# A change to a kernel

A Trainium2 kernel in raw Bass. Each change is traced through the code before it is run; then its result is given, and at the end why.

## The inputs

From the reference program:

~~~python
kernel_name = 'mk_adj_ffn_d1_adj_r2_495cfe'
_drawn_inputs = setup_inputs
def setup_inputs(seed: int=0):
    np.random.seed(seed)
    _w = jnp.asarray
    def _rec_inputs():
        import jax
        import jax.numpy as jnp
        _gk = jax.random.key(seed)
        x = 4.136e-05 + 0.9999 * jax.random.normal(jax.random.fold_in(_gk, 1), (2048, 256), jnp.float32)
        _a = jax.random.bernoulli(jax.random.fold_in(_gk, 2), 0.00195312, (2048, 2048))
        _a = jnp.logical_or(_a, jnp.swapaxes(_a, -1, -2))
        _af = _a.astype(jnp.float32)
        adj = _af
        return (x, adj)
    x, adj = _rec_inputs()
    def _L0_gnn_setup():
        import jax, jax.numpy as jnp
        import numpy as np
        N = 8192
        D_IN = 256
        D_OUT = 256
        AVG_DEG = 32.0
        key = jax.random.key(seed)
        k1, k2, k3, k4 = jax.random.split(key, 4)
        p = AVG_DEG / N
        adjacency = (jax.random.uniform(k1, (N, N)) < p).astype(jnp.float32)
        adjacency = jnp.maximum(adjacency, adjacency.T)
        node_degree = jnp.sum(adjacency, axis=1, keepdims=True) + 1.0
        x = jax.random.normal(k2, (N, D_IN), dtype=jnp.float32)
        W = jax.random.normal(k3, (D_IN, D_OUT), dtype=jnp.float32) * (1.0 / np.sqrt(D_IN))
        b = jax.random.normal(k4, (D_OUT,), dtype=jnp.float32) * 0.01
        return {'x': x, 'adjacency': adjacency, 'node_degree': node_degree, 'W': W, 'b': b}
    _L0_gnn_all = _L0_gnn_setup()
    _L0_gnn_in = {k: v for k, v in _L0_gnn_all.items() if k in ('W', 'b')}
    del _L0_gnn_all
    def _L0_ffn_setup():
        import jax, jax.numpy as jnp
        import numpy as np
        E = 8
        K = 1
        D = 256
        I = 1024
        B, T = (2, 1024)
        key = jax.random.key(seed)
        ks = jax.random.split(key, 7)
        s = 0.02
        x = jax.random.normal(ks[0], (B, T, D), jnp.float32)
        gate_w = jax.random.normal(ks[1], (E, D), jnp.float32) * s
        w1 = jax.random.normal(ks[2], (E, I, D), jnp.float32) * s
        w2 = jax.random.normal(ks[3], (E, D, I), jnp.float32) * s
        w3 = jax.random.normal(ks[4], (E, I, D), jnp.float32) * s
        sw1 = jax.random.normal(ks[5], (I, D), jnp.float32) * s
        sw2 = jax.random.normal(ks[6], (D, I), jnp.float32) * s
        return {'x': x, 'gate_w': gate_w, 'w1': w1, 'w2': w2, 'w3': w3, 'sw1': sw1, 'sw2': sw2}
    _L0_ffn_all = _L0_ffn_setup()
    _L0_ffn_in = {k: v for k, v in _L0_ffn_all.items() if k in ('gate_w', 'w1', 'w2', 'w3', 'sw1', 'sw2')}
    del _L0_ffn_all
    return {'x': x, 'adj': adj, 'L0_gnn_W': _L0_gnn_in['W'], 'L0_gnn_b': _L0_gnn_in['b'], 'L0_ffn_gate_w': _L0_ffn_in['gate_w'], 'L0_ffn_w1': _L0_ffn_in['w1'], 'L0_ffn_w2': _L0_ffn_in['w2'], 'L0_ffn_w3': _L0_ffn_in['w3'], 'L0_ffn_sw1': _L0_ffn_in['sw1'], 'L0_ffn_sw2': _L0_ffn_in['sw2']}
def setup_inputs(seed=0):
    import zlib
    import numpy as np
    out = dict(_drawn_inputs(seed))
    spreads = {}
    factors = {'L0_gnn_b': 8.0}
    for name, (base, spread) in spreads.items():
        noise = np.random.default_rng([zlib.crc32(name.encode()), seed]).standard_normal(out[name].shape)
        drawn = base * np.exp(spread * noise) if base else spread * noise
        out[name] = jnp.asarray(drawn.astype(out[name].dtype))
    for name, factor in factors.items():
        out[name] = (out[name] * factor).astype(out[name].dtype)
    return out
~~~

## The kernel

This version passes the check below. Parts that the changes do not touch are left out, as marked.

~~~python
from contextlib import ExitStack
import concourse.bass as bass
from concourse import mybir
F32 = mybir.dt.float32
F32R = mybir.dt.float32r
BF16 = mybir.dt.bfloat16
I32 = mybir.dt.int32
U32 = mybir.dt.uint32
ALU = mybir.AluOpType
ACT = mybir.ActivationFunctionType
AX_X = mybir.AxisListType.X
P = 128
BANK = 512
EPS = 1e-5
def gnn_moe(nc, x_in, adj_t, w_in, b_in, gate_t, experts, sw1_t, sw2_t, out):
    N, D = out.shape
    E = gate_t.shape[1]
    I = sw1_t.shape[1]
    NT = N // P
    KD = D // P
    NI = I // P
    QT = BANK // P
    NQ = NT // QT
    CJ = 2
    NC = NT // CJ
    RAW = 4
    TURN = NT - 4
    AR = 4
    HALF = 2 * P
    NB = 2 * NQ * NI
    STEPS = NT + E - 1
    WCOL = experts.shape[2]
    W2AT = 2 * KD * I
    EC = 12
    ECW = WCOL // EC
    ER = 4
    EP = [0, W2AT // 4, W2AT, WCOL]
    EUP = W2AT // ECW
    IH = I // BANK
    assert KD == 2 and IH == 2 and NT == NQ * QT and RAW % 2 == 0 and NC % RAW == 0
    ROW = D + 2
    REGION = N + P
    SPARE = E * REGION
    sorted_x = nc.dram_tensor("sorted_x", (SPARE + P, ROW), F32, kind="Internal").ap()
    XR = 4
    base = (nc.sbuf_base + 31) // 32 * 32
    top = [base]
    size = {F32: 4, F32R: 4, BF16: 2, I32: 4, U32: 4}
    def place(name, shape, dtype, at=None):
        n = size[dtype]
        for k in shape[1:]:
            n *= k
        n = (n + 31) // 32 * 32
        where = top if at is None else at
        t = nc.alloc_sbuf_tensor_at(name, shape, dtype, offset=where[0])
        where[0] += n
        assert where[0] <= nc.sbuf_usable_end, (name, where[0])
        return t
    resid = place("resid", [P, NT, D], F32)
    y_at = [top[0]]
    rows = place("rows", [P, NT, ROW], F32)
    norm = rows[:, :, 0:D]
    xfT_hi = place("xfT_hi", [P, 2, KD, BANK], F32R)
    xfT_lo = place("xfT_lo", [P, 2, KD, BANK], F32R)
    y_rows = place("y_rows", [P, STEPS, D], F32, y_at)
    assert y_at[0] <= top[0]
    gel = place("gel", [P, 2, HALF], F32)
    gel_hi = place("gel_hi", [P, 2, HALF], F32R)
    gel_lo = place("gel_lo", [P, 2, HALF], F32R)
    xs = place("xs", [P, XR, ROW], F32)
    pad_row = place("pad_row", [P, ROW], F32)
    xsT_hi = place("xsT_hi", [P, KD, P], F32R)
    xsT_lo = place("xsT_lo", [P, KD, P], F32R)
    ident = place("ident", [P, P], F32)
    ident_r = place("ident_r", [P, P], F32R)
    ones = place("ones", [P, P], BF16)
    before = place("before", [P, P], BF16)
    gate_r = place("gate_r", [P, KD, 2 * E], F32R)
    gate_out = place("gate_out", [P, BANK], F32)
    gate_raw = place("gate_raw", [P, KD, E], F32)
    e_less = place("e_less", [P, NT, E], F32)
    k128 = place("k128", [P, E, NT], F32)
    s_iota = place("s_iota", [P, STEPS, E], F32)
    upto = place("upto", [P, E, E], F32)
    eps = place("eps", [P, 1], F32)
    stats = place("stats", [P, QT, 6], F32)
    mv = place("mv", [P, QT, 2], F32)
    rstd = place("rstd", [P, QT], F32)
    std = place("std", [P, QT], F32)
    shift = place("shift", [P, QT], F32)
    deg = place("deg", [P, QT], F32)
    dinv2 = place("dinv2", [P, QT], F32)
    logit = place("logit", [P, NT, E], F32)
    top1 = place("top1", [P, QT], F32)
    choice = place("choice", [P, QT], F32)
    hot = place("hot", [P, QT, E], F32)
    hot_b = place("hot_b", [P, NT, E], BF16)
    r_a = place("r_a", [P, QT, E], F32)
    rank_base = place("rank_base", [P, E], F32)
    first_row = place("first_row", [P, E], F32)
    counts = place("counts", [P, E], F32)
    gap = place("gap", [P, E], F32)
    weight = place("weight", [P, 3, QT], F32)
    tiles = place("tiles", [P, E], F32)
    ends = place("ends", [P, E], F32)
    r_e = place("r_e", [P, E, NT], F32)
    r_s = place("r_s", [P, STEPS, E], F32)
    pos_f = place("pos_f", [P, QT], F32)
    fill_row = place("fill_row", [P, E], I32)
    step_row = place("step_row", [P, STEPS], I32)
    step_at = place("step_at", [P, STEPS], F32)
    pos = place("pos", [P, NT], U32)
    step_f = place("step_f", [P, STEPS], F32)
    step_chunks = place("step_chunks", [P, STEPS], I32)
    step_i = place("step_i", [P, STEPS], I32)
    step_slot = place("step_slot", [P, STEPS], I32)
    end_i = place("end_i", [P, E], I32)
    table_use = place("table_use", [P, 1], F32)
    row_token = place("row_token", [P, STEPS], U32)
    sw_at = [top[0]]
    sw1_hi = place("sw1_hi", [P, KD, I], F32R)
    sw1_lo = place("sw1_lo", [P, KD, I], F32R)
    sw2_r = place("sw2_r", [P, NI, 2, D], F32R)
    sil = place("sil", [P, I], F32, sw_at)
    hid = place("hid", [P, I], F32, sw_at)
    hidT_hi = place("hidT_hi", [P, NI, P], F32R, sw_at)
    hidT_lo = place("hidT_lo", [P, NI, P], F32R, sw_at)
    eraw_more = place("eraw_more", [P, EC - ER, ECW], F32, sw_at)
    assert sw_at[0] <= top[0]
    eraw = place("eraw", [P, ER, ECW], F32)
    front = [top[0]]
    ering = place("ering", [P, 2, 2, WCOL], F32R)
    zz = place("zz", [P, NT, 2, D], F32R, front)
    araw = place("araw", [P, RAW, CJ, BANK], F32, front)
    a_hi = place("a_hi", [P, AR, BANK], F32R, front)
    a_lo = place("a_lo", [P, AR, BANK], F32R, front)
    sw1_raw = place("sw1_raw", [P, KD, I], F32, front)
    sw2_raw = place("sw2_raw", [P, NI, D], F32, front)
    w_raw = place("w_raw", [P, KD, D], F32, front)
    w_hi = place("w_hi", [P, KD, D], F32R, front)
    w_lo = place("w_lo", [P, KD, D], F32R, front)
    bias = place("bias", [P, D], F32, front)
    agg_at = [front[0]]
    xnT_hi = place("xnT_hi", [P, 2, KD, P], F32R, front)
    xnT_lo = place("xnT_lo", [P, 2, KD, P], F32R, front)
    agg = place("agg", [P, QT, D], F32, agg_at)
    count = place("count", [P, 2, CJ, BANK], BF16, front)
    assert front[0] <= top[0], (front[0], top[0])
    LAST = (NQ - 2) * 2 * NI
    EARLY_RANKS_AT, STD_AT, THIRD_RANKS_AT, XF_AT, GATE_AT, RANKS_AT = 9, 8, 9, 10, 13, 16
    LATE_TANH_AT = 16
    DVE_AT = 26
    EARLY, MORE = 4, 8
    FIRST_ROWS = 3
    STORE_FROM = 3 * EC + ER
    with ExitStack() as ctx:
        bank = [ctx.enter_context(nc.psum_tensor(f"bank{i}", [P, BANK], F32)) for i in range(8)]
        def acc(q, it):
            return bank[(4 if q % 2 else 0) + it]
        def other(q):
            return 0 if q % 2 else 4
        def xf_bank(q, b):
            return bank[other(q + 1) + b]
        def gate_bank(q):
            return bank[4 if q == NQ - 1 else other(q + 1) + 2]
        def logit_in(q):
            return bank[(4, 0, 7, 5)[q]][:, 0:QT * 2 * E]
        def rank_in(q, first, n):
            at = QT * 2 * E + first
            return bank[(4, 0, 7, 5)[q]][:, at:at + n]
        def degree_in(q):
            return bank[other(q) + (3 if q > 0 else 1)][:, 0:QT]
        def up_bank(m):
            stage = min(m // (2 * NI), NQ - 2)
            return bank[(4 if m >= (2 * NQ - 1) * NI else other(stage + 1)) + m % 2]
        def shared_bank(hq, k):
            if hq % 2:
                return acc(min(hq // 2 + 1, NQ - 1), 2 + k)
            return bank[other(min(hq // 2, NQ - 2) + 1) + 2 + k]
        def sem(name):
            return ctx.enter_context(nc.semaphore(name))
        x_first = sem("x_first")
        x_loaded = [sem(f"x_loaded{g}") for g in range(NQ)]
        bias_loaded = sem("bias_loaded")
        w_loaded = sem("w_loaded")
        shared_loaded = sem("shared_loaded")
        gate_loaded = sem("gate_loaded")
        adj_loaded = [sem(f"adj_loaded{r}") for r in range(RAW)]
        consts = sem("consts")
        pool_self = sem("pool_self")
        dve_consts = sem("dve_consts")
        split_hi = sem("split_hi")
        split_lo = sem("split_lo")
        sw_hi_ok = sem("sw_hi_ok")
        sw_lo_ok = sem("sw_lo_ok")
        dve_self = sem("dve_self")
        var_ready = sem("var_ready")
        std_ready = sem("std_ready")
        scale_ready = sem("scale_ready")
        ln_ready = sem("ln_ready")
        xnT_ps = sem("xnT_ps")
        xnT_hi_ok = sem("xnT_hi_ok")
        xnT_lo_ok = sem("xnT_lo_ok")
        z_ps = sem("z_ps")
        z_hi_ok = sem("z_hi_ok")
        z_ok = sem("z_ok")
        z_copied = sem("z_copied")
        bias_added = sem("bias_added")
        adj_hi_ok = sem("adj_hi_ok")
        adj_lo_ok = sem("adj_lo_ok")
        adj_counted = sem("adj_counted")
        agg_tile = sem("agg_tile")
        agg_sum = sem("agg_sum")
        deg_ps = sem("deg_ps")
        dinv_ok = sem("dinv_ok")
        agg_copied = sem("agg_copied")
        agg_free = sem("agg_free")
        xfT_ps = sem("xfT_ps")
        xfT_hi_ok = sem("xfT_hi_ok")
        xfT_lo_ok = sem("xfT_lo_ok")
        gate_ps = sem("gate_ps")
        gate_copied = sem("gate_copied")
        logit_ps = sem("logit_ps")
        logit_ok = sem("logit_ok")
        sh_ps = sem("sh_ps")
        sh_gelu = sem("sh_gelu")
        sh_hi = sem("sh_hi")
        sh_lo = sem("sh_lo")
        sh_used = sem("sh_used")
        sh_free = sem("sh_free")
        hot_ok = sem("hot_ok")
        rank_ps = sem("rank_ps")
        rank_read = sem("rank_read")
        routed = sem("routed")
        z_top_ok = sem("z_top_ok")
        tanh_ok = sem("tanh_ok")
        pos_ok = sem("pos_ok")
        counted = sem("counted")
        scattered = sem("scattered")
        filled = sem("filled")
        ehi_first = [sem(f"ehi_first{h}") for h in range(3)]
        ehi_loaded = [sem(f"ehi_loaded{h}") for h in range(3)]
        eraw_loaded = [sem(f"eraw_loaded{s}") for s in range(EC)]
        elo_ok = sem("elo_ok")
        xs_loaded = [sem(f"xs_loaded{s}") for s in range(XR)]
        xsT_ps = sem("xsT_ps")
        xsT_hi_ok = sem("xsT_hi_ok")
        xsT_lo_ok = sem("xsT_lo_ok")
        up_ps = sem("up_ps")
        silu_ok = sem("silu_ok")
        hid_ok = sem("hid_ok")
        hidT_ps = sem("hidT_ps")
        hidT_hi_ok = sem("hidT_hi_ok")
        hidT_lo_ok = sem("hidT_lo_ok")
        steps_done = sem("steps_done")
        y_copied = sem("y_copied")
        y_ok = sem("y_ok")
        token_ok = sem("token_ok")
        x2_stored = sem("x2_stored")
        out_stored = sem("out_stored")
        def two_tiles(xfT, q, b):
            return xfT[:, q % 2, :, b * HALF:(b + 1) * HALF].rearrange("p k (t n) -> p t k n", t=2)
        def raw_at(e, c):
            slot = c % ER if isinstance(e, int) and e < 2 else c
            return slot, eraw[:, slot, :] if slot < ER else eraw_more[:, slot - ER, :]
        def raws_loaded(e, c):
            if isinstance(e, int) and e < 2:
                return (e * (EC // ER) + (c // ER + 1)) * 16
            return e * 16 + ((2 * (EC // ER) - 1) * 16 if c < ER else -16)
        def shared_piece(i, sw1, sw2):
            if i < 4:
                return sw1[:, i // 2, (i % 2) * BANK:(i % 2 + 1) * BANK]
            return sw2[:, 2 * (i - 4):2 * (i - 3)]
        def piece_bank(i):
            at = bank[(2, 3, 0, 1, 2, 3, 2, 3)[i]][:, :]
            return at if i < 4 else at.rearrange("p (a n) -> p a n", a=2)
        def xsT_in(s):
            if isinstance(s, int) and s == 0:
                return bank[1][:, 0:D]
            if isinstance(s, int) and s == 1:
                return bank[5][:, HALF:HALF + D]
            return bank[7][:, 0:D]
        block = ctx.enter_context(nc.Block())
        @block.sync
        def _(sp):
            def rows_of_x(first, last, loaded):
                sp.dma_start(resid[:, first:last, :], x_in[:, first:last, :]).then_inc(loaded, 16)
            def chunk(q, c, n):
                if n is not None:
                    sp.wait_ge(adj_lo_ok, (n - RAW + 1) * CJ)
                    sp.wait_ge(adj_counted, (n - RAW + 1) * CJ)
                src = adj_t[c * CJ * P:(c + 1) * CJ * P, bass.ds(q * BANK, BANK)]
                sp.dma_start(araw[:, c % RAW, :, :], src.rearrange("(j p) i -> p j i", p=P)
                             ).then_inc(adj_loaded[c % RAW], 16)
            rows_of_x(0, 1, x_first)
            rows_of_x(1, QT, x_loaded[0])
            rows_of_x(QT, 2 * QT, x_loaded[1])
            for c in range(NC):
                chunk(0, c, c if c >= RAW else None)
                if 1 <= c < NQ - 1:
                    rows_of_x((c + 1) * QT, (c + 2) * QT, x_loaded[c + 1])
            with sp.Fori(1, NQ) as q:
                for c in range(NC):
                    chunk(q, c, q * NC + c)
            def rows_of_out(first, last):
                sp.dma_start(out[first * P:last * P, :].rearrange("(t p) d -> p t d", p=P), resid[:, first:last, :]
                             ).then_inc(x2_stored, 16)
            sp.wait_ge(sh_free, NT // 2)
            rows_of_out(0, NT // 2)
            for e in range(E):
                for c in range(EC):
                    n = e * EC + c
                    if n == MORE:
                        sp.wait_ge(counted, 1)
                        for a in range(E):
                            row = sp.value_load(fill_row[0:1, a:a + 1], min_val=0, max_val=SPARE - P)
                            sp.dma_start(sorted_x[bass.ds(row, P), :], pad_row[:]).then_inc(filled, 16)
                    slot, to = raw_at(e, c)
                    if e == 2 and c == ER:
                        sp.wait_ge(sh_used, NB)
                    if e > 2:
                        sp.wait_ge(elo_ok, n - EC + 1)
                    elif n >= ER and slot < ER:
                        sp.wait_ge(elo_ok, n - ER + 1)
                    sp.dma_start(to, experts[e, :, c * ECW:(c + 1) * ECW]).then_inc(eraw_loaded[slot], 16)
                    if n == EC + 1:
                        sp.wait_ge(routed, 1)
                        sp.wait_ge(scattered, 16 * NT)
                        sp.wait_ge(filled, 16 * (E + 1))
                    if EC + 1 <= n < EC + 1 + FIRST_ROWS:
                        for i in range(n - EC - 1, n - EC):
                            row = sp.value_load(step_row[0:1, i:i + 1], min_val=0, max_val=SPARE)
                            sp.dma_start(xs[:, i, :], sorted_x[bass.ds(row, P), :]).then_inc(xs_loaded[i], 16)
                    if n == STORE_FROM:
                        sp.wait_ge(sh_free, 2 * 2 * NQ)
                    if STORE_FROM <= n < STORE_FROM + 3 * NT and (n - STORE_FROM) % 6 == 0:
                        t = NT // 2 + (n - STORE_FROM) // 6
                        rows_of_out(t, t + 1)
            sp.wait_ge(out_stored, 16 * STEPS)
        @block.gpsimd
        def _(pool):
            selfs = [0]
            def then_wait(ins):
                selfs[0] += 1
                ins.then_inc(pool_self, 1)
                pool.wait_ge(pool_self, selfs[0])
            then_wait(pool.memset(ident[:], 0.0))
            pool.affine_select(out=ident[:], in_=ident[:], compare_op=ALU.not_equal, fill=1.0, base=0,
                               pattern=[[-1, P]], channel_multiplier=1).then_inc(consts, 1)
            then_wait(pool.memset(pad_row[:], 0.0))
            pool.memset(pad_row[:, D:D + 1], float(2 * NT * P)).then_inc(consts, 1)
            pool.iota(rows[:, :, D:D + 1], pattern=[[P, NT], [0, 1]], base=0, channel_multiplier=1,
                      allow_small_or_imprecise_dtypes=True).then_inc(consts, 1)
            then_wait(pool.memset(ones[:], 1.0))
            pool.affine_select(out=before[:], in_=ones[:], compare_op=ALU.is_gt, fill=0.0, base=0,
                               pattern=[[1, P]], channel_multiplier=-1).then_inc(consts, 1)
            then_wait(pool.memset(upto[:], 1.0))
            pool.affine_select(out=upto[:], in_=upto[:], compare_op=ALU.is_ge, fill=0.0, base=0,
                               pattern=[[1, E], [-1, E]], channel_multiplier=0).then_inc(consts, 1)
            pool.iota(e_less[:], pattern=[[0, NT], [1, E]], base=-E, channel_multiplier=0,
                      allow_small_or_imprecise_dtypes=True).then_inc(consts, 1)
            pool.iota(k128[:], pattern=[[0, E], [P, NT]], base=0, channel_multiplier=0,
                      allow_small_or_imprecise_dtypes=True).then_inc(consts, 1)
            pool.iota(s_iota[:], pattern=[[1, STEPS], [0, E]], base=0, channel_multiplier=0,
                      allow_small_or_imprecise_dtypes=True).then_inc(consts, 1)
            for start_of in (first_row, rank_base):
                pool.iota(start_of[:], pattern=[[REGION, E]], base=0, channel_multiplier=0,
                          allow_small_or_imprecise_dtypes=True).then_inc(consts, 1)
            pool.iota(step_at[:], pattern=[[P, STEPS]], base=0, channel_multiplier=0,
                      allow_small_or_imprecise_dtypes=True).then_inc(consts, 1)
            def adj_lows(q, first, last):
                for j in range(first, last):
                    adj_low(j % (RAW * CJ), q * NT + j)
            def adj_low(u, n):
                pool.wait_ge(adj_hi_ok, n + 1)
                pool.tensor_tensor(a_lo[:, u % AR, :], araw[:, u // CJ, u % CJ, :],
                                   a_hi[:, u % AR, :].bitcast(F32), ALU.subtract).then_inc(adj_lo_ok, 1)
            def first_lows():
                for t in range(NT):
                    adj_low(t % (RAW * CJ), t)
            def shared_lows(first, n):
                if n == 0:
                    return
                def one(u, m):
                    pool.wait_ge(sh_hi, m + 1)
                    pool.tensor_tensor(gel_lo[:, u, :], gel[:, u, :], gel_hi[:, u, :].bitcast(F32),
                                       ALU.subtract).then_inc(sh_lo, 1)
                if n == 2:
                    for u in range(2):
                        one(u, first + u)
                else:
                    with pool.Fori(0, n // 2) as m:
                        for u in range(2):
                            one(u, m * 2 + (first + u))
            def expert_high(e, slot, h, loaded=ehi_loaded):
                src = experts[bass.ds(e, 1), :, :].rearrange("a p n -> (a p) n")
                pool.dma_start(ering[:, slot, 0, EP[h]:EP[h + 1]], src[:, EP[h]:EP[h + 1]]
                               ).then_inc(loaded[h], 16)
            def end_of(e):
                return pool.value_load(end_i[0:1, bass.ds(e, 1)], min_val=1, max_val=STEPS + 1)
            def low(e, slot, c, first=False):
                if c * ECW in EP:
                    h = EP.index(c * ECW)
                    if first:
                        pool.wait_ge(ehi_first[h], 16)
                    else:
                        pool.wait_ge(ehi_loaded[h], e * 16)
                raw_slot, raw = raw_at(e, c)
                pool.wait_ge(eraw_loaded[raw_slot], raws_loaded(e, c))
                pool.tensor_tensor(ering[:, slot, 1, c * ECW:(c + 1) * ECW], raw,
                                   ering[:, slot, 0, c * ECW:(c + 1) * ECW].bitcast(F32),
                                   ALU.subtract).then_inc(elo_ok, 1)
            def expert(e, slot, last=None, ahead=None, next_at=EC - 3):
                for c in range(EC):
                    static = isinstance(e, int)
                    if c == EC // 4 and last is not None:
                        pool.wait_ge(steps_done, last)
                        if static:
                            low(e, slot, c)
                        expert_high(e, slot, 2)
                        if static:
                            continue
                    if c == next_at and ahead is not None:
                        pool.wait_ge(xsT_ps, ahead)
                        if static:
                            low(e, slot, c)
                        expert_high(e + 1, 1 - slot, 0)
                        expert_high(e + 1, 1 - slot, 1)
                        if static:
                            continue
                    low(e, slot, c)
            def scatter(q, first, last):
                pool.wait_ge(pos_ok, q + 1)
                for t in range(q * QT + first, q * QT + last):
                    pool.indirect_dma_start(out=sorted_x,
                                            out_offset=bass.IndirectOffsetOnAxis(ap=pos[:, t:t + 1], axis=0),
                                            in_=rows[:, t, :], in_offset=None).then_inc(scattered, 16)
            first_lows()
            adj_lows(1, 0, AR)
            for q in range(1, NQ):
                adj_lows(q, AR, NT)
                if q >= 2:
                    scatter(q - 2, 0, QT)
                if q < NQ - 1:
                    shared_lows((q - 1) * 2 * NI, NI)
                    for j in range(AR):
                        adj_lows(q + 1, j, j + 1)
                        shared_lows((q - 1) * 2 * NI + NI + j * NI // AR, NI // AR)
            shared_lows(LAST, 2)
            pool.wait_ge(agg_sum, NQ)
            pool.wait_ge(adj_counted, NQ * NT)
            for h in range(3):
                expert_high(0, 0, h, ehi_first)
                shared_lows(LAST + 2 + 2 * h, 2)
            shared_lows(LAST + 8, 2)
            pool.wait_ge(ln_ready, 2 * NT)
            for h in range(3):
                expert_high(1, 1, h)
            for i in range(QT):
                scatter(2, i, i + 1)
                shared_lows(LAST + 10 + 2 * i, 2)
            for i in range(QT):
                scatter(3, i, i + 1)
                shared_lows(LAST + 18 + 2 * i, 2)
            pool.wait_ge(elo_ok, MORE)
            for c in range(MORE, EC):
                low(0, 0, c, True)
            pool.wait_ge(routed, 1)
            expert(1, 1, ahead=end_of(0), next_at=EC - 1)
            with pool.Fori(1, E // 2 - 1) as pair:
                for u in range(2):
                    expert(pair * 2 + u, u, end_of(pair * 2 + (u - 2)), ahead=end_of(pair * 2 + (u - 1)))
            expert(E - 2, 0, end_of(E - 4), ahead=end_of(E - 3))
            expert(E - 1, 1, end_of(E - 3))
            pool.wait_ge(x2_stored, 16 * (1 + NT // 2))
            for s in range(STEPS):
                pool.wait_ge(token_ok, s + 1)
                pool.wait_ge(y_ok, s + 1)
                pool.indirect_dma_start(out=out, out_offset=bass.IndirectOffsetOnAxis(ap=row_token[:, s:s + 1], axis=0),
                                        in_=y_rows[:, s, :], in_offset=None, bounds_check=NT * P - 1,
                                        oob_is_err=False, compute_op=ALU.add).then_inc(out_stored, 16)
        @block.scalar
        def _(act):
            act.dma_start(w_raw[:], w_in.rearrange("(k p) n -> p k n", p=P)).then_inc(w_loaded, 16)
            def load_table(function):
                act.activation(table_use[:], eps[:], function)
            def stds(k, first=0, last=QT):
                act.wait_ge(var_ready, QT * k + last)
                act.activation(std[:, first:last], mv[:, first:last, 1], ACT.Sqrt, bias=eps[:, 0:1]
                               ).then_inc(std_ready, 1)
            def scaled_rows(t, k):
                act.wait_ge(scale_ready, k)
                act.activation(norm[:, t, :], resid[:, t, :], ACT.Identity, bias=shift[:, t % QT:t % QT + 1],
                               scale=rstd[:, t % QT:t % QT + 1]).then_inc(ln_ready, 1)
            def xn_high(t):
                act.wait_ge(xnT_ps, t + 1)
                if t >= 2:
                    act.wait_ge(z_ps, t - 1)
                act.activation(xnT_hi[:, t % 2], bank[4 + t % 2][:, 0:D].rearrange("p (k n) -> p k n", k=KD),
                               ACT.Copy).then_inc(xnT_hi_ok, 1)
            def z_high(t):
                act.wait_ge(z_ps, t + 1)
                act.activation(zz[:, t, 0, :], bank[6 + t % 2][:, 0:D], ACT.Copy).then_inc(z_hi_ok, 1)
                if t >= QT:
                    act.activation(norm[:, t, :], bank[6 + t % 2][:, 0:D], ACT.Copy).then_inc(z_copied, 1)
            def adj_high(u, loads, used):
                act.wait_ge(adj_loaded[u // CJ], loads * 16)
                if used is not None:
                    act.wait_ge(agg_tile, used)
                act.activation(a_hi[:, u % AR, :], araw[:, u // CJ, u % CJ, :], ACT.Copy).then_inc(adj_hi_ok, 1)
            act.wait_ge(dve_consts, 1)
            load_table(ACT.Sqrt)
            stds(0, 0, 1)
            act.wait_ge(w_loaded, 16)
            act.activation(w_hi[:], w_raw[:], ACT.Copy).then_inc(split_hi, 1)
            act.dma_start(bias[:], b_in.rearrange("(a d) -> a d", a=1).partition_broadcast(P)
                          ).then_inc(bias_loaded, 16)
            xn_high(0)
            stds(0, 1, QT)
            act.wait_ge(consts, 1)
            act.activation(ident_r[:], ident[:], ACT.Copy).then_inc(split_hi, 1)
            xn_high(1)
            LATER = (6, 9)
            for t in range(NT):
                z_high(t)
                if t + 2 < NT:
                    xn_high(t + 2)
                if t % QT == 1 and t // QT + 1 < NQ:
                    stds(t // QT + 1)
                adj_high(t % (RAW * CJ), t // (RAW * CJ) + 1, t - AR + 1 if t >= AR else None)
                if QT <= t + 3 < NT:
                    scaled_rows(t + 3, (t + 3) // QT)
                if t == LATER[0]:
                    act.dma_start(gate_raw[:], gate_t.rearrange("(k p) n -> p k n", p=P)).then_inc(gate_loaded, 16)
                    act.dma_start(sw1_raw[:], sw1_t.rearrange("(k p) n -> p k n", p=P)).then_inc(shared_loaded, 16)
                elif t == LATER[1]:
                    act.dma_start(sw2_raw[:], sw2_t.rearrange("(k p) n -> p k n", p=P)).then_inc(shared_loaded, 16)
            def adj_highs(q, first, last):
                for j in range(first, last):
                    n = q * NT + j
                    adj_high(n % (RAW * CJ), n // (RAW * CJ) + 1, n - AR + 1)
            def copy_sums(q):
                act.wait_ge(agg_sum, q + 1)
                for it in range(QT):
                    act.activation(agg[:, it, :], acc(q, it)[:, 0:D], ACT.Copy).then_inc(agg_copied, 1)
            def tanh_of_z(q):
                act.wait_ge(z_top_ok, q + 1)
                act.activation(weight[:, 1, :], weight[:, 0, :], ACT.Tanh, scale=0.5).then_inc(tanh_ok, 1)
            def xfT_highs(q):
                for b in range(2):
                    act.wait_ge(xfT_ps, 2 * q + b + 1)
                    act.activation(two_tiles(xfT_hi, q, b),
                                   xf_bank(q, b)[:, :].rearrange("p (t k n) -> p t k n", t=2, k=KD),
                                   ACT.Copy).then_inc(xfT_hi_ok, 1)
            def shared_blocks(first, n):
                def one(u, m, early):
                    act.wait_ge(sh_ps, m + 1)
                    if not early:
                        act.wait_ge(sh_lo, m - 1)
                    act.activation(gel[:, u, :], up_bank(first + u)[:, 0:HALF], ACT.Gelu).then_inc(sh_gelu, 1)
                    act.wait_ge(sh_gelu, m + 1)
                    if not early:
                        act.wait_ge(sh_used, m - 1)
                    act.activation(gel_hi[:, u, :], gel[:, u, :], ACT.Copy).then_inc(sh_hi, 1)
                skip = 2 if first == 0 else 0
                for m in range(skip):
                    one(m, m, True)
                if n - skip == 2:
                    for u in range(2):
                        one(u, first + skip + u, False)
                else:
                    with act.Fori(0, (n - skip) // 2) as m:
                        for u in range(2):
                            one(u, m * 2 + (first + skip + u), False)
            def split_gate():
                act.wait_ge(gate_loaded, 16)
                act.activation(gate_r[:, :, 0:E], gate_raw[:], ACT.Copy).then_inc(split_hi, 1)
            def shared_piece_high(i):
                if i == 0:
                    act.wait_ge(shared_loaded, 32)
                    act.wait_ge(agg_free, QT)
                if i >= 4:
                    act.wait_ge(sw_lo_ok, i - (3 if i < 6 else 1))
                raw = shared_piece(i, sw1_raw, sw2_raw)
                act.activation(piece_bank(i), raw, ACT.Copy)
                act.activation(shared_piece(i, sw1_hi, sw2_r[:, :, 0, :]), raw, ACT.Copy).then_inc(sw_hi_ok, 1)
            adj_highs(1, 0, AR)
            copy_sums(0)
            for q in range(1, NQ):
                if q == 1:
                    split_gate()
                for j in range(AR, NT - 1):
                    adj_highs(q, j, j + 1)
                    if q == 1 and AR + 2 <= j < AR + 10:
                        shared_piece_high(j - AR - 2)
                    if j == AR + 3:
                        stds(NQ + q - 1)
                    if AR + 4 <= j < AR + 6:
                        for i in range(2):
                            scaled_rows((q - 1) * QT + 2 * (j - AR - 4) + i, NQ + q - 1)
                xfT_highs(q - 1)
                adj_highs(q, TURN + AR - 1, NT)
                load_table(ACT.Gelu)
                copy_sums(q)
                if q == 1:
                    act.wait_ge(consts, 2)
                    act.dma_start(sorted_x[SPARE:SPARE + P, :], pad_row[:]).then_inc(filled, 16)
                if q < NQ - 1:
                    shared_blocks((q - 1) * 2 * NI, NI)
                    tanh_of_z(q - 1)
                    for j in range(AR):
                        adj_highs(q + 1, j, j + 1)
                        shared_blocks((q - 1) * 2 * NI + NI + j * NI // AR, NI // AR)
            shared_blocks(LAST, STD_AT)
            stds(2 * NQ - 1)
            tanh_of_z(NQ - 2)
            shared_blocks(LAST + STD_AT, XF_AT - STD_AT)
            xfT_highs(NQ - 1)
            shared_blocks(LAST + XF_AT, LATE_TANH_AT - XF_AT)
            tanh_of_z(NQ - 1)
            shared_blocks(LAST + LATE_TANH_AT, 3 * NI - LATE_TANH_AT)
            shared_blocks(LAST + 3 * NI, NI - 2)
            def load_rows(s, u):
                row = act.value_load(step_row[0:1, bass.ds(s, 1)], min_val=0, max_val=SPARE)
                act.dma_start(xs[:, u, :], sorted_x[bass.ds(row, P), :]).then_inc(xs_loaded[u], 16)
            def rows_high(n):
                act.wait_ge(xsT_ps, n)
                act.activation(xsT_hi[:], xsT_in(n - 1).rearrange("p (k n) -> p k n", k=KD), ACT.Copy
                               ).then_inc(xsT_hi_ok, 1)
            def silus(s):
                for h in range(IH):
                    act.wait_ge(up_ps, s * IH + (h + 1))
                    act.activation(sil[:, h * BANK:(h + 1) * BANK], bank[h][:, :], ACT.Silu).then_inc(silu_ok, 1)
            def y_copy(s):
                act.wait_ge(steps_done, s + 2)
                act.activation(y_rows[:, bass.ds(s, 1), :].rearrange("p a d -> p (a d)"), bank[6][:, 0:D],
                               ACT.Copy).then_inc(y_copied, 1)
            def hid_highs(s):
                for h in range(IH):
                    act.wait_ge(hidT_ps, s * IH + (h + 1))
                    act.activation(hidT_hi[:, h * 4:(h + 1) * 4, :],
                                   bank[4 + h][:, :].rearrange("p (k n) -> p k n", n=P), ACT.Copy
                                   ).then_inc(hidT_hi_ok, 1)
            def step(s, u):
                if not isinstance(s, int) or s + 2 < STEPS:
                    act.wait_ge(hid_ok, (s - 1) * IH)
                    load_rows(s + 2, (u + 2) % XR)
                silus(s)
                if not isinstance(s, int) or s + 1 < STEPS:
                    rows_high(s + 2)
                y_copy(s - 1)
                hid_highs(s)
# ... lines 653 to 666 left out
        def _(dve):
            selfs = [0]
            def chained(ins):
                selfs[0] += 1
                ins.then_inc(dve_self, 1)
            def settle():
                dve.wait_ge(dve_self, selfs[0])
            dve.memset(eps[:], EPS).then_inc(dve_consts, 1)
            def statistics(tiles_of, first, last):
                for i in range(first, last):
                    chained(dve.bn_stats(stats[:, i, :], resid[:, tiles_of[i], :]))
            def aggregates(first=0, last=QT):
                settle()
                for i in range(first, last):
                    dve.bn_aggr(mv[:, i, :], stats[:, i, :]).then_inc(var_ready, 1)
            def variances(tiles_of):
                statistics(tiles_of, 0, QT)
                aggregates()
            def normalize(k, tiles_of, first=0, last=QT):
                dve.wait_ge(std_ready, k + 2 if k > 0 else 1 if first == 0 else 2)
                chained(dve.reciprocal(rstd[:, first:last], std[:, first:last]))
                settle()
                for i, t in list(enumerate(tiles_of))[first:last]:
                    dve.tensor_scalar(norm[:, t, :], resid[:, t, :], mv[:, i, 0:1], rstd[:, i:i + 1],
                                      ALU.subtract, ALU.mult).then_inc(ln_ready, 1)
            def scales(k):
                dve.wait_ge(std_ready, k + 2)
                dve.wait_ge(ln_ready, k * QT)
                chained(dve.reciprocal(rstd[:], std[:]))
                settle()
                dve.scalar_tensor_tensor(shift[:], mv[:, :, 0], -1.0, rstd[:], ALU.mult, ALU.mult
                                         ).then_inc(scale_ready, 1)
            def group(q):
                return range(q * QT, (q + 1) * QT)
            def xn_low(t):
                dve.wait_ge(xnT_hi_ok, t + 1)
                dve.tensor_tensor(xnT_lo[:, t % 2], bank[4 + t % 2][:, 0:D].rearrange("p (k n) -> p k n", k=KD),
                                  xnT_hi[:, t % 2].bitcast(F32), ALU.subtract).then_inc(xnT_lo_ok, 1)
            def z_low(t):
                dve.wait_ge(z_hi_ok, t + 1)
                if t >= QT:
                    dve.wait_ge(z_copied, t + 1 - QT)
                dve.tensor_tensor(zz[:, t, 1, :], bank[6 + t % 2][:, 0:D], zz[:, t, 0, :].bitcast(F32),
                                  ALU.subtract).then_inc(z_ok, 1)
            def z_and_bias(t):
                if t == 0:
                    dve.wait_ge(bias_loaded, 16)
                dve.tensor_tensor(norm[:, t, :], bank[6 + t % 2][:, 0:D], bias[:], ALU.add).then_inc(bias_added, 1)
            def add_bias(q):
                dve.wait_ge(z_copied, q * QT)
                for t in group(q):
                    dve.tensor_tensor(norm[:, t, :], norm[:, t, :], bias[:], ALU.add).then_inc(bias_added, 1)
            def count_chunk(q, r, loads, n, first):
                dve.wait_ge(adj_loaded[r], loads * 16)
# ... lines 721 to 723 left out
                else:
                    dve.wait_ge(adj_counted, n * CJ)
                    dve.scalar_tensor_tensor(into, araw[:, r, :, :], 0.0, into, ALU.not_equal, ALU.add
                                             ).then_inc(adj_counted, CJ)
            dve.wait_ge(x_first, 16)
# ... lines 729 to 762 left out
            def split_gate():
                dve.wait_ge(split_hi, 3)
                dve.tensor_tensor(gate_r[:, :, E:2 * E], gate_raw[:], gate_r[:, :, 0:E].bitcast(F32),
                                  ALU.subtract).then_inc(split_lo, 1)
            def shared_pieces(first, last):
                for i in range(first, last):
                    dve.wait_ge(sw_hi_ok, i + 1)
                    dve.tensor_tensor(shared_piece(i, sw1_lo, sw2_r[:, :, 1, :]), piece_bank(i),
                                      shared_piece(i, sw1_hi, sw2_r[:, :, 0, :]).bitcast(F32),
                                      ALU.subtract).then_inc(sw_lo_ok, 1)
            def count_chunks(q, first, last):
                for c in range(first, last):
                    n = q * NC + c
                    count_chunk(q, c % RAW, n // RAW + 1, n, c == 0)
            def inverse_degree(q):
                dve.wait_ge(deg_ps, q + 1)
                chained(dve.tensor_scalar(deg[:], degree_in(q), 1.0, None, ALU.max))
                settle()
                dve.reciprocal(dinv2[:], deg[:]).then_inc(dinv_ok, 1)
            def first_products(q):
                dve.wait_ge(dinv_ok, q + 1)
                dve.wait_ge(bias_added, (q + 1) * QT)
                for it, t in enumerate(group(q)):
                    dve.wait_ge(agg_copied, q * QT + it + 1)
                    low = acc(q, it)[:, D:2 * D]
                    chained(dve.scalar_tensor_tensor(low, low, dinv2[:, it:it + 1], norm[:, t, :], ALU.mult, ALU.add))
            def finish_gnn(q):
                settle()
                for it in range(QT):
                    low = acc(q, it)[:, D:2 * D]
                    chained(dve.scalar_tensor_tensor(low, agg[:, it, :], dinv2[:, it:it + 1], low,
                                                     ALU.mult, ALU.add))
                settle()
                for it, t in enumerate(group(q)):
                    dve.scalar_tensor_tensor(resid[:, t, :], acc(q, it)[:, D:2 * D], 0.0, resid[:, t, :],
                                             ALU.max, ALU.add).then_inc(agg_free, 1)
                dve.wait_ge(agg_free, (q + 1) * QT)
            def xfT_lows(q):
                for b in range(2):
                    dve.wait_ge(xfT_hi_ok, 2 * q + b + 1)
                    dve.tensor_tensor(two_tiles(xfT_lo, q, b),
                                      xf_bank(q, b)[:, :].rearrange("p (t k n) -> p t k n", t=2, k=KD),
                                      two_tiles(xfT_hi, q, b).bitcast(F32),
                                      ALU.subtract).then_inc(xfT_lo_ok, 1)
            def copy_gate(q):
                dve.wait_ge(gate_ps, q + 1)
                dve.tensor_copy(gate_out[0:2 * E, :], gate_bank(q)[0:2 * E, :]).then_inc(gate_copied, 1)
            def logits(q):
                def part(w):
                    return logit_in(q).rearrange("p (t n) -> p t n", t=QT)[:, :, w * E:(w + 1) * E]
                at = logit[:, q * QT:(q + 1) * QT, :]
                dve.wait_ge(logit_ps, q + 1)
                chained(dve.tensor_copy(at, part(1)))
                settle()
                dve.tensor_tensor(at, part(0), at, ALU.add).then_inc(logit_ok, 1)
            def add_shared(hq):
                dve.wait_ge(sh_used, (hq + 1) * NI)
                for k in range(2):
                    chained(dve.tensor_tensor(resid[:, hq * 2 + k, :], shared_bank(hq, k)[:, 0:D],
                                              resid[:, hq * 2 + k, :], ALU.add))
                settle()
                for k in range(2):
                    dve.tensor_tensor(resid[:, hq * 2 + k, :], shared_bank(hq, k)[:, D:2 * D],
                                      resid[:, hq * 2 + k, :], ALU.add).then_inc(sh_free, 1)
            def step(ins):
                chained(ins)
                settle()
            def over_e(ap):
                return ap.rearrange("p (t a) -> p t a", a=1).to_broadcast([P, QT, E])
            def per_e(ap, n):
                return ap.rearrange("p (a e) -> p a e", a=1).to_broadcast([P, n, E])
# ... lines 834 to 844 left out
            def read_ranks(q):
                dve.wait_ge(rank_ps, q + 1)
                step(dve.tensor_tensor(r_a[:], rank_in(q, 0, QT * E).rearrange("p (t e) -> p t e", e=E),
                                       per_e(rank_base[:], QT), ALU.add))
                dve.tensor_tensor(rank_base[:], rank_in(q, QT * E, E), rank_base[:], ALU.add).then_inc(rank_read, 1)
            def place_rows(q):
                dve.wait_ge(rank_read, q + 1)
                step(dve.tensor_tensor(r_a[:], r_a[:], hot[:], ALU.mult))
                chained(dve.tensor_reduce(pos_f[:], r_a[:], AX_X, ALU.add))
                dve.wait_ge(tanh_ok, q + 1)
                step(dve.tensor_scalar(weight[:, 2, :], weight[:, 1, :], -1.0, 1.0, ALU.mult, ALU.add))
                step(dve.reciprocal(weight[:, 2, :], weight[:, 2, :]))
                step(dve.scalar_tensor_tensor(weight[:, 2, :], weight[:, 1, :], 1.0, weight[:, 2, :],
                                              ALU.add, ALU.mult))
                step(dve.reciprocal(weight[:, 1, :], weight[:, 2, :]))
                step(dve.tensor_tensor(rows[:, q * QT:(q + 1) * QT, D + 1], weight[:, 1, :], weight[:, 2, :], ALU.mult))
# ... lines 861 to 912 left out
            def low_chunk(c):
                if c * ECW in EP:
                    dve.wait_ge(ehi_first[EP.index(c * ECW)], 16)
                dve.wait_ge(eraw_loaded[c % ER], (c // ER + 1) * 16)
                dve.tensor_tensor(ering[:, 0, 1, c * ECW:(c + 1) * ECW], eraw[:, c % ER, :],
                                  ering[:, 0, 0, c * ECW:(c + 1) * ECW].bitcast(F32),
                                  ALU.subtract).then_inc(elo_ok, 1)
# ... lines 920 to 930 left out
            step(dve.tensor_tensor(r_e[:], counts[:].rearrange("p (e a) -> p e a", a=1).to_broadcast([P, E, NT]),
                                   k128[:], ALU.is_gt))
            step(dve.tensor_reduce(tiles[:], r_e[:], AX_X, ALU.add))
            step(dve.tensor_scalar(tiles[:], tiles[:], 1.0, None, ALU.max))
            step(dve.tensor_tensor(r_e[:, :, 0:E], per_e(tiles[:], E), upto[:], ALU.mult))
            step(dve.tensor_reduce(ends[:], r_e[:, :, 0:E], AX_X, ALU.add))
            step(dve.tensor_tensor(r_s[:], per_e(ends[:], STEPS), s_iota[:], ALU.is_le))
            step(dve.tensor_reduce(step_f[:], r_s[:], AX_X, ALU.add))
            step(dve.tensor_scalar(step_i[:], step_f[:], float(E - 1), None, ALU.min))
            step(dve.tensor_scalar(step_slot[:], step_i[:], 1, None, ALU.bitwise_and))
            step(dve.tensor_scalar(step_f[:], step_f[:], float(E - 1), float(EC), ALU.min, ALU.mult))
            step(dve.tensor_scalar(step_chunks[:], step_f[:], float(EUP), None, ALU.add))
            step(dve.tensor_scalar(end_i[:], ends[:], 1.0, None, ALU.add))
            step(dve.tensor_scalar(gap[:], tiles[:], float(-P), float(REGION), ALU.mult, ALU.add))
            step(dve.tensor_tensor(r_s[:], r_s[:], per_e(gap[:], STEPS), ALU.mult))
            step(dve.tensor_reduce(step_f[:], r_s[:], AX_X, ALU.add))
            step(dve.tensor_tensor(step_f[:], step_f[:], step_at[:], ALU.add))
            dve.tensor_scalar(step_row[:], step_f[:], float(SPARE), None, ALU.min).then_inc(routed, 1)
            add_shared(2 * NQ - 3)
            def rows_low(n, u):
                dve.wait_ge(xsT_hi_ok, n)
                dve.tensor_tensor(xsT_lo[:], xsT_in(n - 1).rearrange("p (k n) -> p k n", k=KD),
                                  xsT_hi[:].bitcast(F32), ALU.subtract).then_inc(xsT_lo_ok, 1)
                dve.tensor_copy(row_token[:, bass.ds(n - 1, 1)], xs[:, u, D:D + 1]).then_inc(token_ok, 1)
# ... lines 955 to 965 left out
            def hids(s, u):
                for h in range(IH):
                    dve.wait_ge(silu_ok, s * IH + (h + 1))
                    dve.scalar_tensor_tensor(hid[:, h * BANK:(h + 1) * BANK], bank[2 + h][:, :],
                                             xs[:, u, D + 1:D + 2],
                                             sil[:, h * BANK:(h + 1) * BANK], ALU.mult, ALU.mult
                                             ).then_inc(hid_ok, 1)
            def hid_lows(s):
                for h in range(IH):
                    dve.wait_ge(hidT_hi_ok, s * IH + (h + 1))
                    dve.tensor_tensor(hidT_lo[:, h * 4:(h + 1) * 4, :],
                                      bank[4 + h][:, :].rearrange("p (k n) -> p k n", n=P),
                                      hidT_hi[:, h * 4:(h + 1) * 4, :].bitcast(F32), ALU.subtract
                                      ).then_inc(hidT_lo_ok, 1)
            def y_add(s):
                dve.wait_ge(y_copied, s + 1)
                y = y_rows[:, bass.ds(s, 1), :].rearrange("p a d -> p (a d)")
                dve.tensor_tensor(y, bank[6][:, D:2 * D], y, ALU.add).then_inc(y_ok, 1)
            hids(0, 0)
            rows_low(2, 1)
            hid_lows(0)
            add_shared(2 * NQ - 1)
            def one_step(s, u, more):
                hids(s, u)
                if more:
                    rows_low(s + 2, (u + 1) % XR)
                y_add(s - 1)
                hid_lows(s)
# ... lines 994 to 1001 left out
            def transposes(into, source):
                for k in range(KD):
                    ins = pe.transpose(into[:, k * P:(k + 1) * P], source[:, k * P:(k + 1) * P], ident[:])
                return ins
            def keep_clock_up(n):
                for _ in range(n):
                    pe.transpose(bank[0][:, 0:P], ident[:], ident[:])
            def xn_transpose(t):
                pe.wait_ge(ln_ready, t + 1)
                if t >= 2:
                    pe.wait_ge(xnT_lo_ok, t - 1)
                transposes(bank[4 + t % 2], norm[:, t, :]).then_inc(xnT_ps, 1)
# ... lines 1014 to 1043 left out
            def agg_end(q):
                for it in range(QT):
                    ins = pe.matmul(acc(q, it)[:, :], ident_r[:], zz[:, q * QT + it, :, :].rearrange("p h d -> p (h d)"),
                                    start=False, stop=True)
                ins.then_inc(agg_sum, 1)
            def degrees(q):
                pe.wait_ge(adj_counted, (q + 1) * NT)
                for it in range(QT):
                    for j in range(CJ):
                        ins = pe.matmul(degree_in(q)[:, it:it + 1], count[:, q % 2, j, it * P:(it + 1) * P],
                                        ones[:, 0:1], start=j == 0, stop=j == CJ - 1)
                ins.then_inc(deg_ps, 1)
# ... lines 1056 to 1112 left out
            def gate_back(q):
                pe.wait_ge(gate_copied, q + 1)
                pe.wait_ge(agg_free, min(q + 2, NQ) * QT)
                for it in range(QT):
                    ins = pe.transpose(logit_in(q)[:, it * 2 * E:(it + 1) * 2 * E],
                                       gate_out[0:2 * E, it * P:(it + 1) * P], ident[0:2 * E, 0:2 * E])
                ins.then_inc(logit_ps, 1)
# ... lines 1120 to 1153 left out
            def shared(first, n, between={}, to_end=True):
                for m in range(first, first + n + (2 if to_end else 0)):
                    if m - first in between:
                        between[m - first]()
                    if m < first + n:
                        shared_up(m)
                    if m >= first + 2:
                        shared_down(m - 2)
# ... lines 1162 to 1172 left out
            def rows_transpose(s, u, loads):
                pe.wait_ge(xs_loaded[u], loads * 16)
                transposes(xsT_in(s), xs[:, u, 0:D]).then_inc(xsT_ps, 1)
# ... lines 1176 to 1254 left out
def kernel(x, adj, L0_gnn_W, L0_gnn_b, L0_ffn_gate_w, L0_ffn_w1, L0_ffn_w2, L0_ffn_w3, L0_ffn_sw1, L0_ffn_sw2):
# ... lines 1256 to 1258 left out
    def by_rows(w):
        e, r, n = w.shape
        return w.reshape(e, r // P, P, n).transpose(0, 2, 1, 3).reshape(e, P, -1)
# ... lines 1262 to 1276 left out
    args = [nc.dram_tensor(k, v.shape, mybir.dt.from_np(v.dtype), kind="ExternalInput").ap()
            for k, v in arrays.items()]
    out = nc.dram_tensor("out", np.asarray(x).shape, F32, kind="ExternalOutput").ap()
# ... lines 1280 to 1283 left out
~~~

## The check

Each version is built for the chip and then run in the instruction-level simulator with its race detector on. The run must end, and the outputs must be finite and agree with the reference within bounds. A version can fail by a data race, a semaphore race, a deadlock, NaN or inf, wrong values, a read of memory that it has not written, or a refusal by the build. The simulator fills memory that was never written with NaN and refuses most reads of bytes that still belong to an earlier tile.

## Change 1, to the kernel above

~~~diff
--- before.py
+++ after.py
@@ -87,6 +87,7 @@
     mv = place("mv", [P, QT, 2], F32)
     rstd = place("rstd", [P, QT], F32)
     std = place("std", [P, QT], F32)
+    last_word = place("last_word", [P, 1], F32)
     shift = place("shift", [P, QT], F32)
     deg = place("deg", [P, QT], F32)
     dinv2 = place("dinv2", [P, QT], F32)
@@ -479,6 +480,9 @@
                 pool.indirect_dma_start(out=out, out_offset=bass.IndirectOffsetOnAxis(ap=row_token[:, s:s + 1], axis=0),
                                         in_=y_rows[:, s, :], in_offset=None, bounds_check=NT * P - 1,
                                         oob_is_err=False, compute_op=ALU.add).then_inc(out_stored, 16)
+            pool.memset(last_word[:], 2.718)
+            pool.tensor_scalar(last_word[:], last_word[:], EPS, -0.5, ALU.add, ALU.pow)
+            pool.tensor_tensor(last_word[:], last_word[:], last_word[:], ALU.pow)
         @block.scalar
         def _(act):
             act.dma_start(w_raw[:], w_in.rearrange("(k p) n -> p k n", p=P)).then_inc(w_loaded, 16)
~~~

### Trace

1. Hunks in order.
   - Hunk 1 adds `last_word = place("last_word", [P, 1], F32)` between `std` and `shift`. This takes 32 bytes per partition and moves every later SBUF placement up by 32.
   - Hunk 2 appends three Pool instructions after the output scatter loop: a `memset` of `last_word`, a `tensor_scalar` in place with add then pow, and a `tensor_tensor` in place with pow. They touch no semaphore, PSUM bank or DRAM.

2. Does the placement still fit? With N=2048, D=256, E=8, I=1024: NT=16, STEPS=23, WCOL=4096+2048=6144.
   - `resid` 16384 and `rows` 16512 give 32896. The two xfT buffers add 16384, making 49280, and the three gel buffers add 6144, making 55424.
   - `xs` 4128, `pad_row` 1056 and the xsT pair 2048 give 62656. The small tables from `ident` to `row_token` add 9568, making 72224.
   - The sw group adds 32768 (104992), `eraw` 8192 (113184) and `ering` 98304 (211488).
   - With the new 32 the total is 211520, plus `nc.sbuf_base`. The Trainium skill's SBUF page gives about 208 KiB usable, which is 212992, so 1472 bytes remain before the base. The base's value is not printed. A refusal would need it to fall in one 32-byte window, and nothing shown puts it there.

3. Do the overlays survive the shift? `y_at` is taken before `last_word`, and `y_rows` ends 23552 bytes in, below 32896. `sw_at` and `front` are captured after it, so they shift together with their limits. The sw overlay is 4096+4096+4096+4096+16384=32768, exactly the sw group as before. All three asserts keep their margins.

4. Who else touches `last_word`? The name appears only in the three added instructions. Its own 32-byte slot lies outside every overlay, as `shift` now starts after it. No DMA and no other engine can conflict with it.

5. Are the operands legal? All are SBUF F32 [128,1] on Pool, with no PSUM operand. The scalars are immediates, EPS and -0.5. The two operations of `tensor_scalar` are add then pow. The Trainium skill does not say whether Pool's `tensor_tensor` takes pow, so a refusal stays possible but unsupported.

6. Are the values finite? First 2.718. Then (2.718+0.00001)^-0.5, about 0.6066. Then 0.6066^0.6066, about 0.738. In program order there is no NaN or inf, and the memset writes every element before the first read.

7. Is the output affected? The last trip of the scatter loop is s=22. It waits for `token_ok` 23 and `y_ok` 23, and its DMA increments `out_stored`. SP still waits for `out_stored` at 16*23=368. The added instructions wait on nothing and nothing waits on them, so they create no cycle and change no semaphore count.

8. What orders the three added instructions among themselves? Instruction 1 writes all 128 partitions of `last_word`. It has no `.then_inc` and is not wrapped in `then_wait`. Instruction 2 reads and rewrites the same 4 bytes per partition with no `pool.wait_ge` before it. Instruction 3 reads and rewrites them again, also with no wait. The earlier waits on `y_ok` and `token_ok` precede the memset and say nothing about its completion.

9. Could queue order be enough? The Trainium skill's GPSIMD reference says completion gates only what waits on the instruction's semaphore and does not hold back the next Pool instruction. Its measured stale read concerns partitions that a different core wrote. Here each core reads its own 16 partitions, so that hardware case is not met exactly. The page still states no completion guarantee between consecutive instructions, and it has writes complete only when they have drained into SBUF. By the recorded orderings, the write of instruction 1 and the read of instruction 2 have no edge between them.

10. How do the neighbours treat this shape? `then_wait(pool.memset(ident[:], 0.0))` precedes the in-place `affine_select`, and `then_wait(pool.memset(pad_row[:], 0.0))` precedes a memset of one of its columns. `then_wait(pool.memset(upto[:], 1.0))` does the same for an in-place select. In each, `pool_self` carries the missing edge on the same partitions. The added trio has the same dependency with that edge absent, twice: memset to `tensor_scalar`, and `tensor_scalar` to `tensor_tensor`.

11. Weighing. Space, overlays, values and semaphore counts close. The unordered read-after-write and write-after-write on `last_word` stay open on every schedule, since no increment or wait exists between the three. That the final values are unused by any output does not matter to a race detector. The forecast is a data race on `last_word`, first between the memset and the `tensor_scalar`. The remaining doubts are whether same-engine, same-partition Pool order is accepted, and whether the build takes the pow.

Verdict before the run: it fails with a data race (chance of passing: 17 in 100).

### Result

The version was refused by the build.

~~~text
AssertionError: tensor_scalar on nc.gpsimd: op0=add and op1=pow must each be one of bypass, add, subtract, mult, max, min, is_equal, is_gt, is_ge, is_le, is_lt, the Pool engine's TENSOR_SCALAR op set (neuron-cc: NCC_IXCG966 "Instruction engine check failed (Pool)"; a bit-vector op pair is a Vector-engine-only form there, NCC_IBIR766). not_equal and the bit-vector ops run on nc.vector.tensor_scalar; divide, pow, mod and abs_max on neither engine's tensor_scalar
  line 1284, in kernel: gnn_moe(nc, *args, out)
  line 341, in gnn_moe: @block.gpsimd
  line 484, in _: pool.tensor_scalar(last_word[:], last_word[:], EPS, -0.5, ALU.add, ALU.pow)
~~~

## Trying a fix

The build stops at line 484, `pool.tensor_scalar(last_word[:], last_word[:], EPS, -0.5, ALU.add, ALU.pow)`: op0=add is in the Pool `tensor_scalar` set that the message lists, op1=pow is not. The message rules pow out of the Vector engine's `tensor_scalar` as well, so moving the line would not help. Step 5 of the trace doubted only the `tensor_tensor`. The second added hunk brings the line in; no other printed `tensor_scalar` uses pow. A repair that keeps the whole computation must add EPS in an accepted form and still raise the sum to -0.5. `tensor_tensor`, which the list does not cover, can take the exponent from a column filled with -0.5. A second column of `last_word` fits its padded 32 bytes. The added writes get `then_wait`, as the printed `memset` of `ident` has.

~~~diff
--- before.py
+++ after.py
@@ -88,5 +88,5 @@
     rstd = place("rstd", [P, QT], F32)
     std = place("std", [P, QT], F32)
-    last_word = place("last_word", [P, 1], F32)
+    last_word = place("last_word", [P, 2], F32)
     shift = place("shift", [P, QT], F32)
     deg = place("deg", [P, QT], F32)
@@ -481,7 +481,10 @@
                                         in_=y_rows[:, s, :], in_offset=None, bounds_check=NT * P - 1,
                                         oob_is_err=False, compute_op=ALU.add).then_inc(out_stored, 16)
-            pool.memset(last_word[:], 2.718)
-            pool.tensor_scalar(last_word[:], last_word[:], EPS, -0.5, ALU.add, ALU.pow)
-            pool.tensor_tensor(last_word[:], last_word[:], last_word[:], ALU.pow)
+            word, power = last_word[:, 0:1], last_word[:, 1:2]
+            then_wait(pool.memset(word, 2.718))
+            then_wait(pool.memset(power, -0.5))
+            then_wait(pool.tensor_scalar(word, word, EPS, None, ALU.add))
+            then_wait(pool.tensor_tensor(word, word, power, ALU.pow))
+            pool.tensor_tensor(word, word, word, ALU.pow)
         @block.scalar
         def _(act):
~~~

The remaining `tensor_scalar` has only add, which the message lists. Two columns take 8 bytes, padded to the same 32, so no placement moves. Four more increments of `pool_self` are each waited for at their own count, which orders every read after its write. The values stay near 0.6066 and 0.738. The main risk is that the build refuses pow in Pool's `tensor_tensor` too, which the first refusal would have hidden. Chance of passing: 77 in 100.

The patched version passed the check.

The run confirms that this build takes pow in Pool's `tensor_tensor` with a separate exponent column; the patched version was not run on a chip. The patch cures the fault for the check and keeps the whole computation. "The added writes get `then_wait`" is too wide: the final `tensor_tensor` has none. No run tested the waits alone, so their need is not proven. Computing the power with `ACT.Sqrt` and `dve.reciprocal` is another place to mend.

## Why change 1 failed

An operation is accepted per engine and per instruction form: both operations of a Pool `tensor_scalar` have to belong to that form's own set. The rule comes from the build's assertion, which fires while the `@block.gpsimd` body is traced, so no ordering is examined. Before the change, the printed Pool code had no `tensor_scalar`; its `tensor_tensor` calls all used `ALU.subtract`.

On a chip. The build refuses this version, so no program exists and nothing reaches a chip.

The trace in hindsight. Step 5 went wrong. It listed "The two operations of `tensor_scalar` are add then pow" and checked the scalars as immediates, but did not ask whether Pool's `tensor_scalar` takes pow. It put that doubt on the `tensor_tensor`, which the patched version keeps. Step 6 then computed the power as if the operation were available.

Where the layer norm needs a power of -0.5, the kernel uses `ACT.Sqrt` and then `dve.reciprocal`. This does not prove the rule, but it marked pow as the operation to test first.

The space sums in steps 2 and 3 recount correctly. Steps 8 to 10 rightly find no semaphore edge between the three instructions. Whether the race detector would report that is not shown: the build stopped the failing version first, and the patched version has the waits. Step 9 rightly notes that the measured stale read concerns partitions of a different core. Step 11 ranked the race above a build check that comes earlier.

To carry over. When a change adds a `tensor_scalar`, check `op0` and `op1` each against the op set of that instruction on its engine before tracing any ordering. Acceptance of an operation in the Pool `tensor_tensor` does not carry over to the Pool `tensor_scalar`.
